# A change to a kernel

A Trainium2 kernel in raw Bass. Each change is traced through the code before it is run; then its result is given, and at the end why.

## The inputs

From the reference program:

~~~python
kernel_name = 'mk_decoder_preln_d2_seqx_r4_66f58d'
~~~

The reference program's inputs, by name, type and shape:

~~~text
x: float32 [8, 512, 256]
ctx_1024: float32 [8, 512, 256]
mask_BxS2_bf1: bool [8, 512]
L0_attn_q_w: float32 [256, 256]
L0_attn_q_b: float32 [256]
L0_attn_k_w: float32 [256, 256]
L0_attn_k_b: float32 [256]
L0_attn_v_w: float32 [256, 256]
L0_attn_v_b: float32 [256]
L0_attn_pk_w: float32 [256, 256]
L0_attn_pk_b: float32 [256]
L0_attn_pv_w: float32 [256, 256]
L0_attn_pv_b: float32 [256]
L0_xattn_W_q: float32 [256, 256]
L0_xattn_W_kv: float32 [256, 512]
L0_xattn_W_c: float32 [256, 256]
L0_ffn_w_gate: float32 [1024, 256]
L0_ffn_w_up: float32 [1024, 256]
L0_ffn_w_down: float32 [256, 1024]
L1_attn_W_qkv: float32 [256, 3072]
L1_attn_W_out: float32 [1024, 256]
L1_xattn_Wq: float32 [256, 256]
L1_xattn_bq: float32 [256]
L1_xattn_Wk: float32 [256, 256]
L1_xattn_bk: float32 [256]
L1_xattn_Wv: float32 [256, 256]
L1_xattn_bv: float32 [256]
L1_xattn_Wo: float32 [256, 256]
L1_xattn_bo: float32 [256]
L1_ffn_router_W: float32 [256, 8]
L1_ffn_router_b: float32 [8]
L1_ffn_W1: float32 [8, 256, 1024]
L1_ffn_b1: float32 [8, 1024]
L1_ffn_W2: float32 [8, 1024, 256]
L1_ffn_b2: float32 [8, 256]
~~~

## The kernel

This version passes the check below. Parts that the changes do not touch are left out, as marked.

~~~python
from contextlib import ExitStack
import numpy as np
import concourse.bass as bass
from concourse import mybir
F32 = mybir.dt.float32
BF16 = mybir.dt.bfloat16
F32R = mybir.dt.float32r
I32 = mybir.dt.int32
U32 = mybir.dt.uint32
U8 = mybir.dt.uint8
ALU = mybir.AluOpType
ACT = mybir.ActivationFunctionType
AX = mybir.AxisListType
P = 128
B, T, C = 8, 512, 256
NT = T // P
KC = C // P
NX = B * NT
H = 16
EPS = 1e-5
MASKED = -1e9
NEG = -1e30
class Loop:
    def __init__(self, sem, per, before=0):
        self.sem, self.per, self.before = sem, per, before
# ... lines 26 to 36 left out
class Space:
    def __init__(self, nc, ctx, name):
        self.nc, self.ctx, self.name, self.sems = nc, ctx, name, []
    def sb(self, name, shape, dt=F32):
        return self.ctx.enter_context(self.nc.sbuf_tensor(f"{self.name}_{name}", shape, dt))
    def ps(self, name, shape, dt=F32):
        return self.ctx.enter_context(self.nc.psum_tensor(f"{self.name}_{name}", shape, dt))
# ... lines 44 to 91 left out
def spread_attention(nc, name, x_mem, consts, wq_d, wk_d, wv_d, wo_d, ctx_d, rope, mask_d):
    D, R, PAIRS, GROUPS = 16, 2, H // 2, H // 4
# ... lines 94 to 97 left out
    NQK = 4
# ... lines 99 to 102 left out
    at = {}
    for b in range(B):
# ... lines 105 to 130 left out
        for m, ts in enumerate(((-14.4, -12.8), (1.6, 3.2))):
            for part, t in enumerate(ts):
                at[("v", b, m, part)] = o + t
        for c, t in enumerate((24.9, 39.2)):
            at[("back", b, c)] = o + t
# ... lines 136 to 150 stand in the diff
    last_part = {"qk": KC - 1, "v": 1, "out": 1}
    def in_order(kinds, when=lambda st: at[st]):
        return sorted((st for st in at if st[0] in kinds), key=when)
    def counted(steps):
        return {st: n + 1 for n, st in enumerate(steps)}
    def finishing(steps):
        return [st for st in steps if st[0] not in last_part or st[3] == last_part[st[0]]]
    RINGED = ("norm", "qk", "rot", "v", "turn", "back", "out", "mt")
    BY_ACT = ("norm", "qk", "v", "back", "value")
    ACT_DMA = [("stack", 0, 0, 3), ("mdma", 0, 0)]
    pe_steps = in_order(RINGED + ("max", "exact", "value"))
# ... lines 162 to 171 left out
    for n, st in enumerate(pe_steps):
        if st[0] in ("max", "exact"):
# ... lines 174 to 182 left out
    for st in pe_steps:
        if st[0] in ("max", "exact"):
            slot[st] = len(seen) % SLOTS
            reused[st] = seen[-SLOTS] if len(seen) >= SLOTS else None
            seen.append(st)
# ... lines 188 to 208 stand in the diff
            pt_slot[st], pt_freed[st] = pt_free.pop(0)
# ... lines 210 to 213 left out
    with ExitStack() as ctx:
# ... lines 215 to 217 left out
        wq, wk, wv, wo = (s.sb(n, [P, KC, H * D]) for n in ("wq", "wk", "wv", "wo"))
        cos, sin, turnm = s.sb("cos", [P, T]), s.sb("sin", [P, T]), s.sb("turnm", [P, P])
        rows, rsin = s.sb("rows", [P, 2, T]), s.sb("rsin", [P, 2, T])
        parts = s.sb("parts", [P, NQK, 2, T], F32R)
        qs, ks = s.sb("qs", [P, PAIRS, T], F32R), s.sb("ks", [P, PAIRS, T], F32R)
        ones = s.sb("ones", [2, T], F32R)
        nmax = s.sb("nmax", [P, 2, 4, 2 * NT])
# ... lines 225 to 227 left out
        Oraw, O, OT = s.sb("Oraw", [P, 2, T]), s.sb("O", [P, NT, C]), s.sb("OT", [P, KC, T])
# ... lines 229 to 231 left out
        m8, mall, m8r = s.sb("m8", [P, B, T], U8), s.sb("mall", [P, T], BF16), s.sb("m8r", [B, T], U8)
        qmask, kmask = s.sb("qmask", [B, T], F32R), s.sb("kmask", [B, T], F32R)
        S = s.ps("S", [P, SLOTS, R, 512])
        W = s.ps("W", [P, BANKS, 512])
        s_load, s_set, s_pad, s_qmask, s_init = s.sem("load"), s.sem("set"), s.sem("pad"), s.sem("qmask"), s.sem("init")
        s_early, s_ones, s_mask, s_wv, s_stack_act, s_mrow_act = (s.sem(n) for n in ("early", "ones", "mask", "wv_in", "stack_act", "mrow_act"))
        s_wk, s_wq, s_rot, s_m8, s_lows = (s.sem(n) for n in ("wk_in", "wq_in", "rot_in", "m8_in", "lows_in"))
        s_ctx = [s.sem(f"ctx{n}") for n in range(2)]
        s_stack, s_mrow = [s.sem(f"stack{g}") for g in range(GROUPS)], [s.sem(f"mrow{g}") for g in range(GROUPS)]
        s_full, s_act, s_dve = s.sem("full"), s.sem("by_act"), s.sem("by_dve")
        s_guarded, s_maxed, s_scored, s_exped, s_valued = (s.sem(n) for n in ("guarded", "maxed", "scored", "exped", "valued"))
        s_stat, s_root, s_htok, s_high, s_mhi, s_inv = (s.sem(n) for n in ("stat", "root", "htok", "high", "mhi", "inv"))
        s_rope, s_mall = s.sem("rope"), s.sem("mall")
        NDMA, FEWER = 16 * 16, 4 * 16
        ROPE = 4
        def roped(eng, b, n, short=0):
            if (b, n) == (0, 0):
                eng.wait_ge(s_early, ROPE - short)
# ... lines 250 to 270 stand in the diff
                for e in range(2):
                    eng.dma_start(qs[64 * r + QROWS + e:64 * r + QROWS + e + 1, 2 * g:2 * g + 2, :].bitcast(F32),
                                  mrow[32 * e + 8 * r:32 * e + 8 * r + 8, g % 2, :].bitcast(F32)).then_inc(sem, 16)
        def pe_program(pe):
# ... lines 275 to 290 left out
            for st in pe_steps:
# ... lines 292 to 388 left out
                elif kind == "v":
# ... lines 390 to 396 left out
                                      start=(kc == 0), stop=(kc == KC - 1))
# ... lines 398 to 405 stand in the diff
                if kind == "exact":
# ... lines 407 to 439 left out
                elif kind == "high":
# ... lines 441 to 444 left out
                    act.copy(parts[:, n, 0, :], rows[:, n % 2, :]).then_inc(s_high, 1)
                elif kind == "v":
                    act.wait_ge(s_full, nth_full[st])
                    if b >= 2:
# ... lines 449 to 456 stand in the diff
                elif kind == "back":
# ... lines 458 to 461 left out
        def dve_program(dve):
            for st in dve_steps:
                kind, b, n = st[:3]
                src = W[:, bank[first_part(st)], :] if first_part(st) in bank else None
                if kind == "max":
# ... lines 467 to 473 left out
                    dve.tensor_reduce(nmax[:, g % 2, 0:R, n % PER_G], S[:, slot[st], :, :], AX.X, ALU.max, negate=True).then_inc(s_maxed, 1)
                elif kind == "stat":
# ... lines 476 to 478 left out
                    if n == NT - 1:
# ... lines 480 to 491 stand in the diff
                    dve.wait_ge(s_mhi, nth_mhi[st])
# ... lines 493 to 495 left out
                    dve.scalar_tensor_tensor(out=mrow[:, n % 2, :], in0=mhi[:, :].bitcast(F32), scalar=lows[:, 0:1], in1=src[0:64, 0:P],
                                             op0=ALU.mult, op1=ALU.add).then_inc(s_dve, 1)
# ... lines 498 to 533 left out
        def pool_program(pool):
# ... lines 535 to 540 left out
            for st in pool_steps:
                kind, b, n = st[:3]
                if kind == "root":
# ... lines 544 to 549 left out
                    pool.wait_ge(s_root, 4 * b + 2)
# ... lines 551 to 568 stand in the diff
                            pool.wait_ge(s_early, ROPE)
                        pool.tensor_copy(mall[:, :], m8[:, b, :]).then_inc(s_mall, 1)
                    if n % 2 == 0:
                        pool.wait_ge(s_mall, b + 1)
                        pool.tensor_tensor(row, row, mall[:, :], ALU.mult).then_inc(s_rope, 1)
                    else:
                        pool.sem_inc(s_rope, 1)
                    pool.wait_ge(s_high, nth_high[("high", b, n)])
                    if b:
                        for g in (n // 2 * 2, n // 2 * 2 + 1):
# ... lines 579 to 589 stand in the diff
            sp.wait_ge(s_init, 4)
            for r in range(R):
                sp.dma_start(ks[64 * r + QROWS:64 * r + MROWS, :, :].bitcast(F32),
                             ones[:, :].bitcast(F32).unsqueeze(1).to_broadcast([2, PAIRS, T])).then_inc(s_ones, 16)
                for stack, row in ((qs, qmask), (ks, kmask)):
                    sp.dma_start(stack[64 * r + 3 * D:64 * r + 3 * D + 1, :, :].bitcast(F32),
                                 row[0:1, :].bitcast(F32).unsqueeze(1).to_broadcast([1, PAIRS, T])).then_inc(s_mask, 16)
            for st in sp_steps:
                kind, b, n = st[:3]
                if kind == "ctx":
                    if b == 0:
                        continue
# ... lines 602 to 604 left out
                elif kind == "stack":
# ... lines 606 to 613 stand in the diff
                                     row[b:b + 1, :].bitcast(F32).unsqueeze(1).to_broadcast([1, 2, T])).then_inc(s_stack[g], 16)
                elif kind == "mdma":
                    sp.wait_ge(s_dve, nth_dve[("mt", b, n)])
# ... lines 617 to 634 left out
def window_attention(nc, name, x_mem, consts, wq_d, wk_d, wv_d, wo_d, ctx_d, rope, bias_d):
    D, R, PAIRS, GROUPS = 16, 2, H // 2, H // 4
# ... lines 637 to 641 left out
    NQK = 4
# ... lines 643 to 645 left out
    scale = float(D) ** -0.5
# ... lines 647 to 654 stand in the diff
        for i in range(NT):
            at[("stat", b, i)] = o - 35.4 + i
        at[("root", b, 0)] = o - 31.0
        at[("htok", b, 0)] = o - 29.0
        at[("norm", b, 0)] = o - 25.3
# ... lines 660 to 683 left out
        for c, t in enumerate((18.7, 26.7)):
            at[("back", b, c)] = o + t
# ... lines 686 to 700 stand in the diff
    last_part = {"qk": KC - 1, "v": 1, "out": 1}
    def in_order(kinds, when=lambda st: at[st]):
        return sorted((st for st in at if st[0] in kinds), key=when)
# ... lines 704 to 707 left out
    RINGED = ("norm", "qk", "rot", "v", "turn", "back", "out", "mt", "fix")
    BY_ACT = ("norm", "qk", "v", "back", "value")
    ACT_DMA = [("stack", 0, 0, 3), ("mdma", 0, 0)]
    COVERS = ("cover_max", "cover_exact")
    pe_steps = in_order(RINGED + COVERS + ("max", "exact", "value"))
# ... lines 713 to 722 left out
    for n, st in enumerate(pe_steps):
        if st[0] in COVERS + ("max", "exact"):
# ... lines 725 to 733 left out
    for st in pe_steps:
        if st[0] in COVERS:
# ... lines 736 to 738 left out
            seen.append(st)
# ... lines 740 to 750 stand in the diff
    nth_high = counted([st for st in act_steps if st[0] == "high"])
    nth_mhi = counted([st for st in act_steps if st[0] == "mt"])
    nth_turn = counted([st for st in dve_steps if st[0] == "turn"])
# ... lines 754 to 760 stand in the diff
            pt_slot[st], pt_freed[st] = pt_free.pop(0)
# ... lines 762 to 766 left out
    with ExitStack() as ctx:
# ... lines 768 to 770 left out
        wq, wk, wv, wo = (s.sb(n, [P, KC, H * D]) for n in ("wq", "wk", "wv", "wo"))
        cos, sin, turnm = s.sb("cos", [P, T]), s.sb("sin", [P, T]), s.sb("turnm", [P, P])
        rows, rsin = s.sb("rows", [P, 2, T]), s.sb("rsin", [P, 2, T])
        parts = s.sb("parts", [P, NQK, 2, T], F32R)
        qs, ks = s.sb("qs", [P, PAIRS, T], F32R), s.sb("ks", [P, PAIRS, T], F32R)
        ones = s.sb("ones", [2, T], F32R)
        nmax = s.sb("nmax", [P, 2, 4, 2 * NT])
        mhi, mrow, lows = s.sb("mhi", [64, P], F32R), s.sb("mrow", [64, 2, P], F32R), s.sb("lows", [64, 1])
        PT = s.sb("PT", [P, PTS, R, T])
        V = s.sb("V", [P, 2, NT, H, 2 * D])
        Oraw, O, OT = s.sb("Oraw", [P, 2, T]), s.sb("O", [P, NT, C]), s.sb("OT", [P, KC, T])
        rinv = s.sb("rinv", [P, NT, 4])
        stats, mv, rstd, half, eps = s.sb("stats", [P, NT, 6]), s.sb("mv", [P, NT, 2]), s.sb("rstd", [P, NT]), s.sb("half", [P, NT]), s.sb("eps", [P, NT])
        minus, shift = s.sb("minus", [P, NT]), s.sb("shift", [P, NT])
        bqk, bqs, bv = s.sb("bqk", [P, 2 * KC]), s.sb("bqs", [P, KC]), s.sb("bv", [P, KC])
        bvs, bo = s.sb("bvs", [P, KC, P]), s.sb("bo", [P, C])
        band = s.sb("band", [P, 2, 4, 2 * P], BF16)
        band32 = PT[:, 0:2, :, :].rearrange("p h r (i c) -> p h (r i) c", i=2)
        S = s.ps("S", [P, SLOTS, R, 512])
        W = s.ps("W", [P, BANKS, 512])
        s_load, s_set, s_pad, s_ones, s_init = s.sem("load"), s.sem("set"), s.sem("pad"), s.sem("ones"), s.sem("init")
        s_early, s_wv, s_stack_act, s_mrow_act = (s.sem(n) for n in ("early", "wv_in", "stack_act", "mrow_act"))
        s_wk, s_wq, s_rot, s_lows, s_bqk, s_bo = (s.sem(n) for n in ("wk_in", "wq_in", "rot_in", "lows_in", "bqk_in", "bo_in"))
        s_band, s_cast, s_bqs, s_wide, s_bias = s.sem("band_in"), s.sem("cast"), s.sem("bqs"), s.sem("wide"), s.sem("bias")
        s_ctx = [s.sem(f"ctx{n}") for n in range(2)]
        s_stack, s_mrow = [s.sem(f"stack{g}") for g in range(GROUPS)], [s.sem(f"mrow{g}") for g in range(GROUPS)]
        s_full, s_act, s_dve = s.sem("full"), s.sem("by_act"), s.sem("by_dve")
        s_guarded, s_maxed, s_scored, s_exped, s_valued = (s.sem(n) for n in ("guarded", "maxed", "scored", "exped", "valued"))
        s_stat, s_root, s_htok, s_high, s_mhi, s_inv = (s.sem(n) for n in ("stat", "root", "htok", "high", "mhi", "inv"))
        s_rope = s.sem("rope")
        NDMA, FEWER = 12 * 16, 0
        ROPE = 3
        def roped(eng, b, n, short=0):
            if (b, n) == (0, 0):
                eng.wait_ge(s_early, ROPE - short)
# ... lines 806 to 826 stand in the diff
                for e in range(2):
                    eng.dma_start(qs[64 * r + QROWS + e:64 * r + QROWS + e + 1, 2 * g:2 * g + 2, :].bitcast(F32),
                                  mrow[32 * e + 8 * r:32 * e + 8 * r + 8, g % 2, :].bitcast(F32)).then_inc(sem, 16)
        def pe_program(pe):
# ... lines 831 to 846 left out
            for st in pe_steps:
                kind, b, n = st[:3]
                if kind in COVERS:
                    t = unit(n)[1] + (kind == "cover_exact")
                    if st == pe_steps[0]:
                        pe.wait_ge(s_cast, 1)
                    dst = free_slot((kind[6:], b, n))
                    for r in range(R):
                        rows_r = slice(HALF * r, HALF * r + HALF)
                        for h in range(2):
                            pe.matmul(dst[HALF * h:HALF * h + HALF, r, :], ident_bf[rows_r, rows_r],
                                      band[rows_r, h, t:t + 2, :].rearrange("p i c -> p (i c)"), start=True, stop=False, skip_group_check=True)
# ... lines 859 to 971 left out
                elif kind == "v":
# ... lines 973 to 980 left out
                    if part == 1:
# ... lines 982 to 989 stand in the diff
                if kind == "exact":
# ... lines 991 to 993 left out
                    else:
                        act.wait_ge(s_cast, 1)
# ... lines 996 to 1019 left out
                elif kind == "qk":
                    act.wait_ge(s_full, nth_full[st])
                    before = ("rope", b, n - 2) if n >= 2 else ("rope", b - 1, n + 2)
# ... lines 1023 to 1029 stand in the diff
                    act.activation(rows[:, n % 2, :], src, ACT.Identity, bias=bqk[:, KC + c:KC + c + 1] if n % 2 else bqs[:, c:c + 1],
                                   scale=1.0 if n % 2 else scale).then_inc(s_act, 1)
                elif kind == "high":
                    roped(act, b, n, 1)
# ... lines 1034 to 1036 left out
                    act.copy(parts[:, n, 0, :], rows[:, n % 2, :]).then_inc(s_high, 1)
                elif kind == "v":
                    act.wait_ge(s_full, nth_full[st])
                    if b >= 2:
# ... lines 1041 to 1048 stand in the diff
                elif kind == "back":
# ... lines 1050 to 1053 left out
        def dve_program(dve):
            for st in dve_steps:
                kind, b, n = st[:3]
                src = W[:, bank[first_part(st)], :] if first_part(st) in bank else None
                if kind == "max":
# ... lines 1059 to 1062 left out
                    if b == 0 and n == 0:
                        dve.wait_ge(s_init, 1)
                    dve.wait_ge(s_guarded, nth_max[st])
                    p, t = unit(n)
                    n0 = p % 2 * NT + 2 * t
# ... lines 1068 to 1074 stand in the diff
                    dve.tensor_tensor(bo[:, :], src[:, 0:C], bo[:, :], ALU.add).then_inc(s_dve, 1)
                elif kind == "stat":
                    if b and n == 0:
                        dve.wait_ge(s_root, 4 * b)
                    dve.bn_stats(stats[:, n, :], x_mem[:, NT + b * NT + n, :]).then_inc(s_stat, 1)
                    if n == NT - 1:
# ... lines 1081 to 1091 stand in the diff
                    dve.wait_ge(s_mhi, nth_mhi[st])
# ... lines 1093 to 1095 left out
                    dve.scalar_tensor_tensor(out=mrow[:, n % 2, :], in0=mhi[:, :].bitcast(F32), scalar=lows[:, 0:1], in1=src[0:64, 0:P],
                                             op0=ALU.mult, op1=ALU.add).then_inc(s_dve, 1)
# ... lines 1098 to 1134 left out
        def pool_program(pool):
# ... lines 1136 to 1141 left out
            for st in pool_steps:
# ... lines 1143 to 1154 left out
                elif kind == "bias":
                    pool.wait_ge(s_htok, NT * (b + 1))
                    pool.wait_ge(s_dve, nth_dve[("fix", 0, 0)])
                    xt = x_mem[:, NT + b * NT:NT + (b + 1) * NT, :]
                    pool.tensor_tensor(xt, xt, bo[:, :].unsqueeze(1).to_broadcast([P, NT, C]), ALU.add).then_inc(s_bias, 1)
                else:
                    row, base = rows[:, n % 2, :], ROPE * (nth_rope[st] - 1)
# ... lines 1162 to 1171 stand in the diff
                        for g in (n // 2 * 2, n // 2 * 2 + 1):
                            stacked(pool, b - 1, g)
                    pool.tensor_tensor(parts[:, n, 1, :], row, parts[:, n, 0, :].bitcast(F32), ALU.subtract).then_inc(s_rope, 1)
        def sp_program(sp):
# ... lines 1176 to 1189 stand in the diff
            for r in range(R):
                sp.dma_start(ks[HALF * r + QROWS:HALF * r + MROWS, :, :].bitcast(F32),
                             ones[:, :].bitcast(F32).unsqueeze(1).to_broadcast([2, PAIRS, T])).then_inc(s_ones, 16)
            for st in sp_steps:
# ... lines 1194 to 1200 left out
                elif kind == "stack":
# ... lines 1202 to 1209 stand in the diff
        with nc.Block() as block:
# ... lines 1211 to 1226 left out
def self_attention(nc, x_mem, consts, wq_d, wk_d, wv_d, wo_d):
    D = 64
# ... lines 1229 to 1274 left out
    RINGED = ("q", "k", "v", "norm", "mt", "sum", "out")
# ... lines 1276 to 1281 left out
    for kind in ("exact", "max", "av", "sum"):
        counted[kind] = lambda k, kind=kind: k == kind
    class Pass:
        def __init__(self, which, prev=None):
# ... lines 1286 to 1295 left out
    first, last = Pass("first", whole), Pass("last", whole)
# ... lines 1297 to 1300 left out
        wq, wk, wv = (s.sb(n, [P, KC, H * D], F32R) for n in ("wq", "wk", "wv"))
# ... lines 1302 to 1305 left out
        nmax = s.sb("nmax", [P, NT, P])
        mrow = s.sb("mrow", [P, T], F32R)
        ones_r, ones = s.sb("ones_r", [P, P], F32R), s.sb("ones", [P, D])
# ... lines 1309 to 1319 left out
        s_load, s_set, s_cast, s_low = s.sem("load"), s.sem("set"), s.sem("cast"), s.sem("low")
# ... lines 1321 to 1595 left out
    def __init__(self, s, tensor, banks, steps, drained_by, before=None):
        self.tensor, self.banks, self.steps = tensor, banks, steps
        self.before = before or self
# ... lines 1599 to 1602 left out
        for st, e in zip(steps, self.who):
# ... lines 1604 to 1619 left out
    def wait_full(self, eng, it, st, iterations=0):
        self.full.wait(eng, it, self.place[st] + 1 + iterations * self.full.per)
    def wait_drained(self, eng, it, st, iterations=0):
# ... lines 1623 to 1625 left out
BAND = LOOKBACK + P
# ... lines 1627 to 1653 left out
        bias, shift, phrase = s.sb("bias", [P, 2, BAND]), s.sb("shift", [P, BAND]), s.sb("phrase", [P, BAND])
# ... lines 1655 to 1659 left out
        pair, epair, nmax = s.sb("pair", [P, NT, 2]), s.sb("epair", [P, NT, 2]), s.sb("nmax", [P, NT])
# ... lines 1661 to 1675 left out
        s_stat = Loop(s.sem("stat"), 2 * NT)
# ... lines 1677 to 1894 left out
INNER = 1024
# ... lines 1896 to 1915 left out
        wq = {n: s.sb("wq_" + n, [P, 2 * INNER], BF16) for n in names}
        part, mean, winv = s.sb("part", [P, 3]), s.sb("mean", [P, 3]), s.sb("winv", [P, 3])
        ones = s.sb("ones", [P, P])
# ... lines 1919 to 1942 left out
        s_stat = Loop(s.sem("stat"), 2 * NT)
# ... lines 1944 to 2201 left out
        later32, later, ones = s.sb("later32", [P, P]), s.sb("later", [P, P], BF16), s.sb("ones", [P, P], BF16)
# ... lines 2203 to 2205 left out
        row = s.sb("row", [P, NX])
# ... lines 2207 to 2375 left out
    s_turned, s_moved, s_first, s_act, s_dve, s_second, s_y = (s.sem(n) for n in ("turned", "moved", "first", "by_act", "by_dve", "second", "y"))
# ... lines 2377 to 2504 left out
def build(nc, a, outs, phases=("band", "cross0", "ffn", "self", "cross1", "moe")):
    with ExitStack() as ctx:
# ... lines 2507 to 2538 left out
            self_attention(nc, x_mem, consts, a["L1_attn_W_q"], a["L1_attn_W_k"], a["L1_attn_W_v"], a["L1_attn_W_out"])
        if "cross1" in phases:
            window_attention(nc, "cross1", x_mem, consts, a["L1_xattn_WqT"], a["L1_xattn_WkT"], a["L1_xattn_WvT"], a["L1_xattn_WoT"],
                             a["ctx_T"], (a["cos1"], a["sin1"], a["turn1"]),
                             (a["L1_xattn_bq"], a["L1_xattn_bk"], a["L1_xattn_bv"], a["L1_xattn_bo"]))
        if "moe" in phases:
            mixture(nc, x_all, consts, a, outs)
        else:
# ... lines 2547 to 2551 left out
def rotation_tables():
    D = C // H
# ... lines 2554 to 2570 left out
def spread_order():
    D = C // H
# ... lines 2573 to 2591 left out
        last = p - 1
# ... lines 2593 to 2604 left out
def laid_out(inputs):
# ... lines 2606 to 2618 left out
    qkv = a["L1_attn_W_qkv"].reshape(C, -1, 3)
    for n, name in enumerate("qkv"):
        m[f"L1_attn_W_{name}"] = qkv[:, :, n]
    m["L1_attn_W_out"] = a["L1_attn_W_out"]
    for n in "qkvo":
        order = spread if n in "qk" else slice(None)
        m[f"L1_xattn_W{n}T"] = a[f"L1_xattn_W{n}"].T[:, order]
        m[f"L1_xattn_b{n}"] = a[f"L1_xattn_b{n}"][order]
    for n in ("router_W", "router_b", "W1", "b1", "W2", "b2"):
        m[f"L1_ffn_{n}"] = a[f"L1_ffn_{n}"]
    m["L1_ffn_W1"] = m["L1_ffn_W1"].reshape(-1, KC, P, D_FF).transpose(0, 2, 1, 3)
    return {k: np.ascontiguousarray(v) for k, v in m.items()}
# ... lines 2631 to 2642 left out
~~~

## The check

Each version is built for the chip and then run in the instruction-level simulator with its race detector on. The run must end, and the outputs must be finite and agree with the reference within bounds. A version can fail by a data race, a semaphore race, a deadlock, NaN or inf, wrong values, a read of memory that it has not written, or a refusal by the build. The simulator fills memory that was never written with NaN and refuses most reads of bytes that still belong to an earlier tile.

## Change 1, to the kernel above

~~~diff
--- before.py
+++ after.py
@@ -136,15 +136,21 @@
         for m, ts in enumerate(((41.6, 42.0), (43.2, 43.25))):
             for part, t in enumerate(ts):
                 at[("out", b, m, part)] = o + t
-    start = {("htok", 0, 0): -29.2, ("norm", 0, 0): -28.0, ("norm", 0, 1): -27.9,
-             ("rot", 0, 1): -29.0, ("rope", 0, 1): -28.9, ("high", 0, 1): -27.6,
-             ("cosine", 0, 0): -27.3, ("rot", 0, 0): -27.0, ("rope", 0, 0): -26.65, ("high", 0, 0): -26.9,
-             ("rot", 0, 3): -26.4, ("rope", 0, 3): -26.0, ("high", 0, 3): -25.8,
-             ("rot", 0, 2): -25.5, ("rope", 0, 2): -25.4, ("high", 0, 2): -25.0}
-    for n, t in ((1, -30.0), (0, -27.5), (3, -27.2), (2, -26.3)):
+    start = {("root", 0, 0): -31.5, ("htok", 0, 0): -31.1, ("root", 1, 0): -31.0, ("htok", 1, 0): -28.3,
+             ("init", 0, 0): -31.4, ("cosine", 0, 0): -29.65,
+             ("rot", 0, 1): -29.5, ("rope", 0, 1): -29.6, ("high", 0, 1): -29.15,
+             ("rot", 0, 0): -29.4, ("rope", 0, 0): -29.0, ("high", 0, 0): -29.0,
+             ("rot", 0, 3): -28.2, ("rope", 0, 3): -28.0, ("high", 0, 3): -27.8,
+             ("rot", 0, 2): -27.7, ("rope", 0, 2): -27.5, ("high", 0, 2): -26.5, ("mall", 0, 0): -30.95, ("cast", 0, 0): -30.9}
+    for c in range(KC):
+        start[("norm", 0, c)] = -30.9 + 0.1 * c
+    for i in range(NT):
+        start[("stat", 0, i)] = -40.0 + i
+        start[("stat", 1, i)] = -31.2 + 0.05 * i
+    for n, t in ((1, -30.0), (0, -29.8), (3, -28.8), (2, -28.0)):
         for part in range(KC):
             start[("qk", 0, n, part)] = t + 0.1 * part
-    for m, t in enumerate((-29.5, -28.5)):
+    for m, t in enumerate((-29.2, -28.5)):
         for part in range(2):
             start[("v", 0, m, part)] = t + 0.1 * part
     at.update(start)
@@ -188,21 +194,21 @@
     def soon(st, lag):
         return min(at[st] + lag, next_use.get(st, 1e9) - 0.01)
     act_steps = in_order(("exact", "htok", "high", "mt") + BY_ACT)
-    act_steps = sorted(act_steps + ACT_DMA, key=lambda st: -26.5 if st[0] == "stack" else at[st])
+    act_steps = sorted(act_steps + ACT_DMA, key=lambda st: -28.95 if st[0] == "stack" else at[st])
     act_steps = [st for st in act_steps if st in finishing(act_steps) and (st[0] != "value" or st[3] == NT - 1)]
     dve_kinds = ("rot", "turn", "out", "mt")
     dve_steps = finishing(in_order(("max", "stat") + dve_kinds, lambda st: soon(st, 0.3) if st[0] in dve_kinds else at[st]))
-    dve_steps = sorted(dve_steps + [("cosine", 0, 0), ("rope", 0, 0)],
+    dve_steps = sorted(dve_steps + [("cosine", 0, 0), ("rope", 0, 0), ("init", 0, 0), ("cast", 0, 0)],
                        key=lambda st: soon(st, 0.3) if st[0] in dve_kinds else at[st])
     nth_act = counted([st for st in act_steps if st[0] in BY_ACT])
     nth_dve = counted([st for st in dve_steps if st[0] in dve_kinds])
     nth_high = counted([st for st in act_steps if st[0] == "high"])
     nth_mhi = counted([st for st in act_steps if st[0] == "mt"])
     nth_turn = counted([st for st in dve_steps if st[0] == "turn"])
-    pool_steps = in_order(("root", "rope"))
+    pool_steps = in_order(("root", "rope", "mall"))
     pool_steps.remove(("rope", 0, 0))
     nth_rope = counted([st for st in pool_steps if st[0] == "rope"])
-    sp_steps = [st for st in in_order(("ctx", "stack", "mdma")) if st not in ACT_DMA]
+    sp_steps = [st for st in in_order(("ctx", "stack", "mdma")) if st not in ACT_DMA + [("stack", 0, 0, 1)]]
     pt_slot, pt_freed, pt_free = {}, {}, [(n, None) for n in range(PTS)]
     for st in pe_steps:
         if st[0] == "exact":
@@ -250,21 +256,22 @@
             else:
                 eng.wait_ge(s_rope, ROPE * nth_rope[("rope", b, n)] - short)
         def stacked(eng, b, g):
-            eng.wait_ge(s_stack[g], NDMA * (b + 1) - FEWER - (3 * 16 if g == 0 else 0))
+            eng.wait_ge(s_stack[g], NDMA * (b + 1) - FEWER - (4 * 16 if g == 0 else 0))
             if b == 0 and g == 0:
-                eng.wait_ge(s_stack_act, 3 * 16)
+                eng.wait_ge(s_stack_act, 4 * 16)
         def rows_in(eng, b, g):
             if (b, g) == (0, 0):
                 eng.wait_ge(s_mrow_act, 64)
             else:
                 eng.wait_ge(s_mrow[g], 64 * (b + (g > 0)))
-        def stack_dmas(eng, st, sem):
-            g, (which, r) = st[2], ((1, 0), (1, 1), (0, 0), (0, 1))[st[3]]
+        def stack_dmas(eng, g, which, r, parts_of, sem):
             qk = g // 2 * 2 + which
             stack = (qs, ks)[which]
             pair = slice(2 * g, 2 * g + 2)
             from_ = slice(64 * (g % 2) + 32 * r, 64 * (g % 2) + 32 * r + 32)
             for j, e in enumerate((0, 0, 1) if which else (0, 1, 0)):
+                if e not in parts_of:
+                    continue
                 eng.dma_start(stack[64 * r + j * D:64 * r + (j + 1) * D, pair, :].bitcast(F32), parts[from_, qk, e, :].bitcast(F32)).then_inc(sem, 16)
         def maxima_dmas(eng, g, sem):
             for r in range(R):
@@ -398,8 +405,8 @@
                     if part == 1:
                         m.then_inc(s_full, 1)
         def act_program(act):
+            act.dma_start(wq[:, :, :], wq_d.rearrange("(k p) n -> p k n", p=P)).then_inc(s_wq, 16)
             act.dma_start(wv[:, :, :], wv_d.rearrange("(k p) n -> p k n", p=P)).then_inc(s_wv, 16)
-            act.dma_start(wq[:, :, :], wq_d.rearrange("(k p) n -> p k n", p=P)).then_inc(s_wq, 16)
             for st in act_steps:
                 kind, b, n = st[:3]
                 src = W[:, bank[first_part(st)], :] if first_part(st) in bank else None
@@ -449,8 +456,9 @@
                         act.wait_ge(s_valued, nth_value[("value", b - 2, GROUPS - 1, 2 * n + 1)])
                     act.copy(V[:, b % 2, 2 * n:2 * n + 2, :, 0:D], src.rearrange("p (i h d) -> p i h d", i=2, d=D)).then_inc(s_act, 1)
                 elif kind == "stack":
-                    roped(act, b, 0)
-                    stack_dmas(act, st, s_stack_act)
+                    act.wait_ge(s_high, nth_high[("high", b, 0)])
+                    for r in range(R):
+                        stack_dmas(act, 0, 0, r, (0,), s_stack_act)
                 elif kind == "mdma":
                     act.wait_ge(s_dve, nth_dve[("mt", b, n)])
                     maxima_dmas(act, n, s_mrow_act)
@@ -480,12 +488,13 @@
                         dve.wait_ge(s_stat, 2 * NT * b + NT)
                         for i in range(NT):
                             dve.bn_aggr(mv[:, i, :], stats[:, i, :]).then_inc(s_stat, 1)
-                        if b == 0:
-                            dve.memset(nmax[:, :, :, :], 0.0).then_inc(s_init, 1)
-                            dve.memset(ones[:, :].bitcast(F32), 1.0).then_inc(s_init, 1)
-                            dve.wait_ge(s_qmask, 16)
-                            dve.tensor_copy(qmask[:, :], m8r[:, :]).then_inc(s_init, 1)
-                            dve.tensor_scalar(kmask[:, :], m8r[:, :], -MASKED, MASKED, ALU.mult, ALU.add).then_inc(s_init, 1)
+                elif kind == "init":
+                    dve.memset(nmax[:, :, :, :], 0.0).then_inc(s_init, 1)
+                    dve.memset(ones[:, :].bitcast(F32), 1.0).then_inc(s_init, 1)
+                elif kind == "cast":
+                    dve.wait_ge(s_qmask, 16)
+                    dve.tensor_copy(qmask[:, :], m8r[:, :]).then_inc(s_init, 1)
+                    dve.tensor_scalar(kmask[:, :], m8r[:, :], -MASKED, MASKED, ALU.mult, ALU.add).then_inc(s_init, 1)
                 elif kind == "mt":
                     if b == 0 and n == 0:
                         dve.wait_ge(s_lows, 16)
@@ -551,18 +560,24 @@
                     pool.tensor_tensor(shift[:, :], mv[:, :, 0], rstd[:, :], ALU.mult).then_inc(s_root, 1)
                     pool.wait_ge(s_root, 4 * b + 3)
                     pool.tensor_tensor(shift[:, :], shift[:, :], minus[:, :], ALU.mult).then_inc(s_root, 1)
-                    if b == 0:
-                        pool.wait_ge(s_m8, 16)
-                        pool.tensor_copy(mall[:, :], m8[:, b, :]).then_inc(s_mall, 1)
+                elif kind == "mall":
+                    pool.wait_ge(s_m8, 16)
+                    pool.tensor_copy(mall[:, :], m8[:, b, :]).then_inc(s_mall, 1)
                 else:
                     row, base = rows[:, n % 2, :], ROPE * (nth_rope[st] - 1)
                     if b == 0:
                         pool.wait_ge(s_rot, 48)
                     pool.wait_ge(s_act, nth_act[("qk", b, n, KC - 1)])
-                    pool.wait_ge(s_dve, nth_dve[("rot", b, n)])
-                    pool.tensor_tensor(row, row, cos[:, :], ALU.mult).then_inc(s_rope, 1)
+                    if (b, n) == (0, 1):
+                        turned = parts[:, n, 1, :].bitcast(F32)
+                    else:
+                        turned = row
+                        pool.wait_ge(s_dve, nth_dve[("rot", b, n)])
+                    pool.tensor_tensor(turned, row, cos[:, :], ALU.mult).then_inc(s_rope, 1)
                     pool.wait_ge(s_rope, base + 1)
-                    pool.tensor_tensor(row, row, rsin[:, n % 2, :], ALU.add).then_inc(s_rope, 1)
+                    if (b, n) == (0, 1):
+                        pool.wait_ge(s_dve, nth_dve[("rot", b, n)])
+                    pool.tensor_tensor(row, turned, rsin[:, n % 2, :], ALU.add).then_inc(s_rope, 1)
                     pool.wait_ge(s_rope, base + 2)
                     if n == 0:
                         if b == 1:
@@ -579,11 +594,11 @@
                             stacked(pool, b - 1, g)
                     pool.tensor_tensor(parts[:, n, 1, :], row, parts[:, n, 0, :].bitcast(F32), ALU.subtract).then_inc(s_rope, 1)
         def sp_program(sp):
+            sp.dma_start(m8r[:, :], mask_d).then_inc(s_qmask, 16)
             sp.dma_start(wk[:, :, :], wk_d.rearrange("(k p) n -> p k n", p=P)).then_inc(s_wk, 16)
             sp.dma_start(cT[:, 0, :, :], ctx_d[0].rearrange("(k p) t -> p k t", p=P)).then_inc(s_ctx[0], 16)
             for t, d in zip((turnm, sin, cos), rope[::-1]):
                 sp.dma_start(t[:, :], d).then_inc(s_rot, 16)
-            sp.dma_start(m8r[:, :], mask_d).then_inc(s_qmask, 16)
             sp.dma_start(m8[:, :, :], mask_d.unsqueeze(0).partition_broadcast(P)).then_inc(s_m8, 16)
             sp.dma_start(lows[:, :], consts["lows_d"]).then_inc(s_lows, 16)
             sp.dma_start(wo[:, :, :], wo_d.rearrange("(k p) n -> p k n", p=P)).then_inc(s_load, 16)
@@ -606,8 +621,18 @@
                     g, (which, r) = n, ((1, 0), (1, 1), (0, 0), (0, 1))[st[3]]
                     if b and st[3] == 0:
                         sp.wait_ge(s_scored, nth_exact[("exact", b - 1, PER_G * g + PER_G - 1)])
+                    if (b, g) == (0, 0):
+                        for e in range(2):
+                            if which and e == 0:
+                                sp.wait_ge(s_high, nth_high[("high", b, which)])
+                            elif e:
+                                roped(sp, b, which)
+                            for r in range(R):
+                                if which or e:
+                                    stack_dmas(sp, g, which, r, (e,), s_stack[g])
+                        continue
                     roped(sp, b, g // 2 * 2 + which)
-                    stack_dmas(sp, st, s_stack[g])
+                    stack_dmas(sp, g, which, r, (0, 1), s_stack[g])
                     if b:
                         stack, row = ((qs, qmask), (ks, kmask))[which]
                         sp.dma_start(stack[64 * r + 3 * D:64 * r + 3 * D + 1, 2 * g:2 * g + 2, :].bitcast(F32),
@@ -647,8 +672,8 @@
     def unit(u):
         return u // PER_G * 2 + u % 2, u // 2 % 2
     at = {}
-    at[("wide", 0, 0)] = -15.0
-    at[("fix", 0, 0)] = -14.0
+    at[("wide", 0, 0)] = -7.5
+    at[("fix", 0, 0)] = -2.5
     for b in range(B):
         o = UNITS * b
         at[("ctx", b, 0)] = o - 36.0
@@ -686,15 +711,21 @@
         for m, t in enumerate((27.4, 31.4)):
             for part in range(2):
                 at[("out", b, m, part)] = o + t + 0.3 * part
-    start = {("htok", 0, 0): -29.2, ("norm", 0, 0): -28.0, ("norm", 0, 1): -27.9,
-             ("rot", 0, 1): -29.0, ("rope", 0, 1): -28.9, ("high", 0, 1): -27.6,
-             ("cosine", 0, 0): -27.3, ("rot", 0, 0): -27.0, ("rope", 0, 0): -26.65, ("high", 0, 0): -26.9,
-             ("rot", 0, 3): -26.4, ("rope", 0, 3): -26.0, ("high", 0, 3): -25.8,
-             ("rot", 0, 2): -25.5, ("rope", 0, 2): -25.4, ("high", 0, 2): -25.0}
-    for n, t in ((1, -30.0), (0, -27.5), (3, -27.2), (2, -26.3)):
+    start = {("root", 0, 0): -31.5, ("htok", 0, 0): -31.1, ("root", 1, 0): -31.0, ("htok", 1, 0): -28.3,
+             ("init", 0, 0): -31.4, ("cosine", 0, 0): -29.65,
+             ("rot", 0, 1): -29.5, ("rope", 0, 1): -29.6, ("high", 0, 1): -29.15,
+             ("rot", 0, 0): -29.4, ("rope", 0, 0): -29.0, ("high", 0, 0): -29.0,
+             ("rot", 0, 3): -28.2, ("rope", 0, 3): -28.0, ("high", 0, 3): -27.8,
+             ("rot", 0, 2): -27.7, ("rope", 0, 2): -27.5, ("high", 0, 2): -26.5, ("cast", 0, 0): -28.9, ("bias", 0, 0): 2.0}
+    for c in range(KC):
+        start[("norm", 0, c)] = -30.9 + 0.1 * c
+    for i in range(NT):
+        start[("stat", 0, i)] = -40.0 + i
+        start[("stat", 1, i)] = -31.2 + 0.05 * i
+    for n, t in ((1, -30.0), (0, -29.8), (3, -28.8), (2, -28.0)):
         for part in range(KC):
             start[("qk", 0, n, part)] = t + 0.1 * part
-    for m, t in enumerate((-29.5, -28.5)):
+    for m, t in enumerate((-29.2, -28.5)):
         for part in range(2):
             start[("v", 0, m, part)] = t + 0.1 * part
     at.update(start)
@@ -740,11 +771,11 @@
     def soon(st, lag):
         return min(at[st] + lag, next_use.get(st, 1e9) - 0.01)
     act_steps = in_order(("exact", "htok", "high", "mt") + BY_ACT)
-    act_steps = sorted(act_steps + ACT_DMA, key=lambda st: -26.5 if st[0] == "stack" else at[st])
+    act_steps = sorted(act_steps + ACT_DMA, key=lambda st: -28.95 if st[0] == "stack" else at[st])
     act_steps = [st for st in act_steps if st in finishing(act_steps) and (st[0] != "value" or st[3] == NT - 1)]
     dve_kinds = ("rot", "turn", "out", "mt", "fix")
     dve_steps = finishing(in_order(("max", "stat", "wide") + dve_kinds, lambda st: soon(st, 0.3) if st[0] in dve_kinds else at[st]))
-    dve_steps = sorted(dve_steps + [("cosine", 0, 0), ("rope", 0, 0)],
+    dve_steps = sorted(dve_steps + [("cosine", 0, 0), ("rope", 0, 0), ("init", 0, 0), ("cast", 0, 0)],
                        key=lambda st: soon(st, 0.3) if st[0] in dve_kinds else at[st])
     nth_act = counted([st for st in act_steps if st[0] in BY_ACT])
     nth_dve = counted([st for st in dve_steps if st[0] in dve_kinds])
@@ -754,7 +785,7 @@
     pool_steps = in_order(("root", "rope", "bias"))
     pool_steps.remove(("rope", 0, 0))
     nth_rope = counted([st for st in pool_steps if st[0] == "rope"])
-    sp_steps = [st for st in in_order(("ctx", "stack", "mdma")) if st not in ACT_DMA]
+    sp_steps = [st for st in in_order(("ctx", "stack", "mdma")) if st not in ACT_DMA + [("stack", 0, 0, 1)]]
     pt_slot, pt_freed, pt_free = {}, {}, [(n, None) for n in range(PTS)]
     for st in pe_steps:
         if st[0] == "exact":
@@ -806,21 +837,22 @@
             else:
                 eng.wait_ge(s_rope, ROPE * nth_rope[("rope", b, n)] - short)
         def stacked(eng, b, g):
-            eng.wait_ge(s_stack[g], NDMA * (b + 1) - FEWER - (3 * 16 if g == 0 else 0))
+            eng.wait_ge(s_stack[g], NDMA * (b + 1) - FEWER - (4 * 16 if g == 0 else 0))
             if b == 0 and g == 0:
-                eng.wait_ge(s_stack_act, 3 * 16)
+                eng.wait_ge(s_stack_act, 4 * 16)
         def rows_in(eng, b, g):
             if (b, g) == (0, 0):
                 eng.wait_ge(s_mrow_act, 64)
             else:
                 eng.wait_ge(s_mrow[g], 64 * (b + (g > 0)))
-        def stack_dmas(eng, st, sem):
-            g, (which, r) = st[2], ((1, 0), (1, 1), (0, 0), (0, 1))[st[3]]
+        def stack_dmas(eng, g, which, r, parts_of, sem):
             qk = g // 2 * 2 + which
             stack = (qs, ks)[which]
             pair = slice(2 * g, 2 * g + 2)
             from_ = slice(64 * (g % 2) + 32 * r, 64 * (g % 2) + 32 * r + 32)
             for j, e in enumerate((0, 0, 1) if which else (0, 1, 0)):
+                if e not in parts_of:
+                    continue
                 eng.dma_start(stack[64 * r + j * D:64 * r + (j + 1) * D, pair, :].bitcast(F32), parts[from_, qk, e, :].bitcast(F32)).then_inc(sem, 16)
         def maxima_dmas(eng, g, sem):
             for r in range(R):
@@ -982,8 +1014,8 @@
                         m.then_inc(s_full, 1)
         act_qk = [st for st in act_steps if st[0] == "qk"]
         def act_program(act):
+            act.dma_start(wq[:, :, :], wq_d.rearrange("(k p) n -> p k n", p=P)).then_inc(s_wq, 16)
             act.dma_start(wv[:, :, :], wv_d.rearrange("(k p) n -> p k n", p=P)).then_inc(s_wv, 16)
-            act.dma_start(wq[:, :, :], wq_d.rearrange("(k p) n -> p k n", p=P)).then_inc(s_wq, 16)
             for st in act_steps:
                 kind, b, n = st[:3]
                 src = W[:, bank[first_part(st)], :] if first_part(st) in bank else None
@@ -1023,7 +1055,7 @@
                     if before in at:
                         roped(act, *before[1:])
                     if b == 0 and st == act_qk[0]:
-                        act.wait_ge(s_bqk, 64)
+                        act.wait_ge(s_bqk, 32)
                         act.activation(bqs[:, :], bqk[:, 0:KC], ACT.Identity, scale=scale).then_inc(s_bqs, 1)
                         act.wait_ge(s_bqs, 1)
                     c = n // 2
@@ -1041,8 +1073,9 @@
                         act.wait_ge(s_valued, nth_value[("value", b - 2, GROUPS - 1, 2 * n + 1)])
                     act.copy(V[:, b % 2, 2 * n:2 * n + 2, :, 0:D], src.rearrange("p (i h d) -> p i h d", i=2, d=D)).then_inc(s_act, 1)
                 elif kind == "stack":
-                    roped(act, b, 0)
-                    stack_dmas(act, st, s_stack_act)
+                    act.wait_ge(s_high, nth_high[("high", b, 0)])
+                    for r in range(R):
+                        stack_dmas(act, 0, 0, r, (0,), s_stack_act)
                 elif kind == "mdma":
                     act.wait_ge(s_dve, nth_dve[("mt", b, n)])
                     maxima_dmas(act, n, s_mrow_act)
@@ -1068,7 +1101,7 @@
                     dve.tensor_reduce(nmax[:, g % 2, 0:R, n0:n0 + 2], S[:, slot[st], :, :].rearrange("p r (i c) -> p r i c", i=2),
                                       AX.X, ALU.max, negate=True).then_inc(s_maxed, 1)
                 elif kind == "wide":
-                    dve.wait_ge(s_bo, 48)
+                    dve.wait_ge(s_bo, 32)
                     dve.tensor_copy(bvs[:, :, :], bv[:, :].unsqueeze(2).to_broadcast([P, KC, P])).then_inc(s_wide, 1)
                 elif kind == "fix":
                     dve.wait_ge(s_full, nth_full[st])
@@ -1081,11 +1114,12 @@
                         dve.wait_ge(s_stat, 2 * NT * b + NT)
                         for i in range(NT):
                             dve.bn_aggr(mv[:, i, :], stats[:, i, :]).then_inc(s_stat, 1)
-                        if b == 0:
-                            dve.memset(nmax[:, :, :, :], 0.0).then_inc(s_init, 1)
-                            dve.memset(ones[:, :].bitcast(F32), 1.0).then_inc(s_init, 1)
-                            dve.wait_ge(s_band, 16)
-                            dve.tensor_copy(band[:, :, :, :], band32).then_inc(s_cast, 1)
+                elif kind == "init":
+                    dve.memset(nmax[:, :, :, :], 0.0).then_inc(s_init, 1)
+                    dve.memset(ones[:, :].bitcast(F32), 1.0).then_inc(s_init, 1)
+                elif kind == "cast":
+                    dve.wait_ge(s_band, 16)
+                    dve.tensor_copy(band[:, :, :, :], band32).then_inc(s_cast, 1)
                 elif kind == "mt":
                     if b == 0 and n == 0:
                         dve.wait_ge(s_lows, 16)
@@ -1162,10 +1196,16 @@
                     if b == 0:
                         pool.wait_ge(s_rot, 48)
                     pool.wait_ge(s_act, nth_act[("qk", b, n, KC - 1)])
-                    pool.wait_ge(s_dve, nth_dve[("rot", b, n)])
-                    pool.tensor_tensor(row, row, cos[:, :], ALU.mult).then_inc(s_rope, 1)
+                    if (b, n) == (0, 1):
+                        turned = parts[:, n, 1, :].bitcast(F32)
+                    else:
+                        turned = row
+                        pool.wait_ge(s_dve, nth_dve[("rot", b, n)])
+                    pool.tensor_tensor(turned, row, cos[:, :], ALU.mult).then_inc(s_rope, 1)
                     pool.wait_ge(s_rope, base + 1)
-                    pool.tensor_tensor(row, row, rsin[:, n % 2, :], ALU.add).then_inc(s_rope, 1)
+                    if (b, n) == (0, 1):
+                        pool.wait_ge(s_dve, nth_dve[("rot", b, n)])
+                    pool.tensor_tensor(row, turned, rsin[:, n % 2, :], ALU.add).then_inc(s_rope, 1)
                     pool.wait_ge(s_rope, base + 2)
                     pool.wait_ge(s_high, nth_high[("high", b, n)])
                     if b:
@@ -1176,14 +1216,12 @@
             sp.dma_start(wk[:, :, :], wk_d.rearrange("(k p) n -> p k n", p=P)).then_inc(s_wk, 16)
             sp.dma_start(cT[:, 0, :, :], ctx_d[0].rearrange("(k p) t -> p k t", p=P)).then_inc(s_ctx[0], 16)
             for n, d in enumerate(bias_d[:2]):
-                for c in range(KC):
-                    sp.dma_start(bqk[:, n * KC + c:n * KC + c + 1], d[c * P:(c + 1) * P].unsqueeze(1)).then_inc(s_bqk, 16)
+                sp.dma_start(bqk[:, n * KC:(n + 1) * KC].unsqueeze(2), d.rearrange("(c p) -> p c", p=P).unsqueeze(2)).then_inc(s_bqk, 16)
             for t, d in zip((turnm, sin, cos), rope[::-1]):
                 sp.dma_start(t[:, :], d).then_inc(s_rot, 16)
             sp.dma_start(band32, consts["window_band"]).then_inc(s_band, 16)
             sp.dma_start(lows[:, :], consts["lows_d"]).then_inc(s_lows, 16)
-            for c in range(KC):
-                sp.dma_start(bv[:, c:c + 1], bias_d[2][c * P:(c + 1) * P].unsqueeze(1)).then_inc(s_bo, 16)
+            sp.dma_start(bv[:, :].unsqueeze(2), bias_d[2].rearrange("(c p) -> p c", p=P).unsqueeze(2)).then_inc(s_bo, 16)
             sp.dma_start(bo[:, :], bias_d[3].unsqueeze(0).partition_broadcast(P)).then_inc(s_bo, 16)
             sp.dma_start(wo[:, :, :], wo_d.rearrange("(k p) n -> p k n", p=P)).then_inc(s_load, 16)
             sp.wait_ge(s_init, 2)
@@ -1202,8 +1240,18 @@
                     g, (which, r) = n, ((1, 0), (1, 1), (0, 0), (0, 1))[st[3]]
                     if b and st[3] == 0:
                         sp.wait_ge(s_scored, nth_exact[("exact", b - 1, PER_G * g + PER_G - 1)])
+                    if (b, g) == (0, 0):
+                        for e in range(2):
+                            if which and e == 0:
+                                sp.wait_ge(s_high, nth_high[("high", b, which)])
+                            elif e:
+                                roped(sp, b, which)
+                            for r in range(R):
+                                if which or e:
+                                    stack_dmas(sp, g, which, r, (e,), s_stack[g])
+                        continue
                     roped(sp, b, g // 2 * 2 + which)
-                    stack_dmas(sp, st, s_stack[g])
+                    stack_dmas(sp, g, which, r, (0, 1), s_stack[g])
                 elif kind == "mdma":
                     sp.wait_ge(s_dve, nth_dve[("mt", b, n)])
                     maxima_dmas(sp, n, s_mrow[n])
~~~

### Trace

1. Hunks in order.
   - Spread times: new times for `root`/`htok`/`norm`/`stat` of b=0, some for b=1; new steps `init`, `cast`, `mall`.
   - Step lists: ACT's stack key becomes -28.95; DVE gains `init` and `cast`; Pool gains `mall`; SP drops `("stack",0,0,1)`.
   - `stacked` counts 4*16 where it had 3*16; `stack_dmas` gains `parts_of`.
   - ACT loads `wq` before `wv`. ACT's stack step waits on `s_high` and issues only part 0 of `qs`.
   - DVE's `s_init` writes become separate steps.
   - Pool: `mall` is its own step; `rope(0,1)` keeps its cosine product in `parts[:,1,1,:]`.
   - SP: the mask load goes first; the (0,0) stack is split by part.
   - Window: the same, plus later `wide`/`fix`/`bias`, `cast` at -28.9, `s_bqk` 64 to 32, `s_bo` 48 to 32, merged bias DMAs.

2. Do the stack counts add up? In `stack_dmas`, `which`=0 uses parts (0,1,0) and `which`=1 uses (0,0,1).
   - ACT, `which`=0, parts (0,), two r: 2*2 = 4 DMAs, so `s_stack_act` reaches 64 = 4*16.
   - SP keeps `st[3]` values 0 and 2. Value 0 gives `which`=1: e=0 issues 2 per r (4), e=1 issues 1 per r (2). Value 2 gives `which`=0: e=0 issues none, e=1 issues 2. The sum is 8, or 128.
   - Spread threshold at b=0: 256-64-64 = 128. At b=1: 512-128 = 384 = 128+256, since b=1 sends 12 stacks and 4 mask rows. At b=7: 2048-128 = 1920 = 128+7*256.
   - Window: 192-64 = 128, then 320 = 128+192.
   
   Every transfer of the group is in a full sum, and full sums are what the Trainium skill asks of DMA semaphores.

3. Is each source written before its DMA? Part 0 of `parts` is written by `act.copy(parts[:, n, 0, :] ...).then_inc(s_high, 1)`. ACT waits on `nth_high[("high",0,0)]`, with high(0,0) at -29.0 and stack at -28.95 on the same queue. SP waits on high(0,1) before e=0 of `ks`, and on `roped(sp,0,1)` or `roped(sp,0,0)` before e=1. The `continue` skips only the `if b:` mask row, which b=0 never sent. These sources are covered.

4. Does the early product in `rope(0,1)` race? The product reads `rows[:,1,:]` after the qk wait and writes `parts[:,1,1,:]`. PE's rot(0,1) also only reads the row. The add writes the row after `pool.wait_ge(s_dve, nth_dve[("rot", b, n)])`, so PE's read and the `rsin` write are finished. The add reads `turned` after `base + 1`. The final subtract overwrites `parts[:,1,1,:]` after `base + 2`. SP sends that part only after `roped`, the full ROPE count. The operands are in SBUF, legal for GpSimd, and the product is read back as F32 before the subtract writes the F32R view. No gap appears in either phase.

5. Do the new queue orders form a cycle?
   - DVE (rot carries lag 0.3): stat(0), init -31.4, stat(1) -31.2, [spread cast -30.9], cosine -29.65, rot(0,1) about -29.2, rot(0,0) about -29.1, rope(0,0) -29.0.
   - Pool: root(0) -31.5, root(1) -31.0, mall -30.95, rope(0,1) -29.6, rope(0,3) -28.0, rope(0,2) -27.5.
   - ACT: htok(0) -31.1, norms -30.9 and -30.8, qk1 -29.9, qk0 -29.7, high1 -29.15, v0 -29.1, high0 -29.0, stack, qk3 -28.7, htok(1) -28.3.
   - PE: norm, qk1, qk0, rot1, rot0, v0, qk3.
   
   stat(1) waits on `s_root` 4, which root(0) gives from batch 0's aggregates. The cosine product needs qk0, which ACT reaches first. high1 needs Pool's third increment, which needs rot1, which stands behind the cosine product on DVE. rope(0,0) needs high0, and high0 needs the early count less one. qk3 waits for rope(0,1), whose subtract needs high1, already issued. These edges all run forward.

6. Statistics of b=1: are `stats` and `mv` overwritten too soon? `dve.wait_ge(s_root, 4 * b)` holds until root(0) has read `mv`. `rstd` and `shift` are rewritten by root(1) while htok(0) may read them; the guard would be in the left-out root lines, so it is not guessed.

7. Initial values and masks. `s_init` still gets four increments in the same order in spread (nmax, ones, qmask, kmask), so `sp.wait_ge(s_init, 4)` is met. `s_qmask` is fed by SP's first DMA, ahead of that wait. In window, `sp.wait_ge(s_init, 2)` is met by the two memsets. `mall` for b=0 is written once after `s_m8`, and `pool.wait_ge(s_mall, b + 1)` keeps its meaning. The counts hold.

8. The merged bias DMAs. `bqk`: two DMAs, 32; `bv` and `bo`: 32. Shapes are [128,2,1] on both sides, with SBUF partitions in dim 0 and element (c p) going to column c, matching the former per-c slices. One-element descriptors are slow, yet few. DVE's `wide` and the ACT wait carry the new totals.

9. Window `cast` is the doubtful move. It goes from stat(0,3) to -28.9, behind cosine, both rots and rope(0,0), which need PE work. PE has `if st == pe_steps[0]: pe.wait_ge(s_cast, 1)` inside `kind in COVERS`. Were a cover PE's first step, PE would wait on DVE while DVE waited on qk: a cycle. Norm(0,0) now stands at -30.9, ahead of qk at -30.0. The cover times are in left-out lines.

10. Were the first cover late, would it be ordered after `cast`? The explicit wait is then not taken. rot(0,3) on DVE comes at about -27.9, after `cast`; a PE step that reuses its bank waits for DVE and so also for `cast`. Whether that happens before the first cover depends on BANKS and the cover times, not printed. ACT's first use of PT, which overlays `band32`, has `act.wait_ge(s_cast, 1)`.

11. `fix` at -2.5 follows `wide` at -7.5 on DVE, and Pool's bias(0) at 2.0 waits for `nth_dve[("fix", 0, 0)]`. The first out is at 27.4, so that chain runs forward.

12. Weighing: all printed counts agree, and the riskiest new access, the product in `parts[:,1,1,:]`, is closed by the moved rot wait and `base + 2`. The remaining doubt is the window cover against the later `cast`: a deadlock if a cover leads PE, a race if one comes early without its wait. No printed line places a cover there, so a pass is forecast with moderate confidence.

Verdict before the run: it passes the check (chance of passing: 66 in 100).

### Result

The version was refused by the build.

~~~text
ValueError: Your last dimension for in_L1_xattn_bq ap.ap=[[1, 128], [128, 2]] isn't contiguous! This results in O(n) DMAs for 1 element each. Fix or silence with `dma_start(..., allow_slow_non_contiguous=True)` or `with nc.allow_non_contiguous_dma(reason=...)`, which add [1, 1] padding
  line 2589, in build: window_attention(nc, "cross1", x_mem, consts, a["L1_xattn_WqT"], a["L1_xattn_WkT"], a["L1_xattn_WvT"], a["L1_xattn_WoT"],
  line 1271, in window_attention: @block.sync
  line 1273, in _: sp_program(sp)
  line 1219, in sp_program: sp.dma_start(bqk[:, n * KC:(n + 1) * KC].unsqueeze(2), d.rearrange("(c p) -> p c", p=P).unsqueeze(2)).then_inc(s_bqk, 16)
~~~

## Trying a fix

The build refuses the first merged bias load: for `in_L1_xattn_bq` the pattern is [[1, 128], [128, 2]], so each partition's two elements lie 128 apart in DRAM. `d.rearrange("(c p) -> p c", p=P)` makes that step from the flat bias, with P = 128 and KC = 2; the trailing `unsqueeze(2)` leaves no unit-step last dimension in the pattern that is tested. Step 8 took the one-element runs for merely slow. The bq line set it off; the same line serves bk, and the `bv` line has the same slip. A repair needs a contiguous last dimension, unless the slow form is allowed. Restoring the column loads and counts 64 and 48 would do, but laying q, k and v biases out as [P, KC] in `laid_out` keeps the merged DMAs.

~~~diff
--- before.py
+++ after.py
@@ -1217,10 +1217,10 @@
             sp.dma_start(cT[:, 0, :, :], ctx_d[0].rearrange("(k p) t -> p k t", p=P)).then_inc(s_ctx[0], 16)
             for n, d in enumerate(bias_d[:2]):
-                sp.dma_start(bqk[:, n * KC:(n + 1) * KC].unsqueeze(2), d.rearrange("(c p) -> p c", p=P).unsqueeze(2)).then_inc(s_bqk, 16)
+                sp.dma_start(bqk[:, n * KC:(n + 1) * KC], d).then_inc(s_bqk, 16)
             for t, d in zip((turnm, sin, cos), rope[::-1]):
                 sp.dma_start(t[:, :], d).then_inc(s_rot, 16)
             sp.dma_start(band32, consts["window_band"]).then_inc(s_band, 16)
             sp.dma_start(lows[:, :], consts["lows_d"]).then_inc(s_lows, 16)
-            sp.dma_start(bv[:, :].unsqueeze(2), bias_d[2].rearrange("(c p) -> p c", p=P).unsqueeze(2)).then_inc(s_bo, 16)
+            sp.dma_start(bv[:, :], bias_d[2]).then_inc(s_bo, 16)
             sp.dma_start(bo[:, :], bias_d[3].unsqueeze(0).partition_broadcast(P)).then_inc(s_bo, 16)
             sp.dma_start(wo[:, :, :], wo_d.rearrange("(k p) n -> p k n", p=P)).then_inc(s_load, 16)
@@ -2672,5 +2672,6 @@
         order = spread if n in "qk" else slice(None)
         m[f"L1_xattn_W{n}T"] = a[f"L1_xattn_W{n}"].T[:, order]
-        m[f"L1_xattn_b{n}"] = a[f"L1_xattn_b{n}"][order]
+        bias = a[f"L1_xattn_b{n}"][order]
+        m[f"L1_xattn_b{n}"] = bias if n == "o" else bias.reshape(KC, P).T
     for n in ("router_W", "router_b", "W1", "b1", "W2", "b2"):
         m[f"L1_ffn_{n}"] = a[f"L1_ffn_{n}"]
~~~

Element (p, c) of the new layout is bias c * 128 + p, the value the old column loads placed there, and each partition reads two adjacent elements. The waits of 32 still count two DMAs each, and `bo` stays flat. The new layout passes only if the input declarations follow the shapes from `laid_out`, which is likely. A hidden fault could be the late window `cast` against the first cover, so the forecast is moderate. Chance of passing: 66 in 100.

The patched version failed with a data race.

~~~text
RaceCondition: Single-core race (core 0)
READ(cross1_band) without proper synchronization with prior op WRITE(cross1_band) which is DVE instruction #2338, but this READ is only synchronized with DVE instructions through #2337.
Prior Instruction I-17127 : DVE TensorCopy wait:S[cross1_band_in]>=16 out=[dt.bfloat16@cross1_band_set:[[2048, 128], [1, 2048]]] in=[dt.float32@cross1_PT_set:[[8192, 128], [1, 2048]]]  update:S[cross1_cast]++1
Current Instruction I-12159 :  PE Matmult out=[dt.float32@cross1_S_set:[[2048, 64], [1, 512]]] in=[dt.bfloat16@cross1_band_set:[[2048, 64], [1, 512]], dt.bfloat16@all_ident_bf_set:[[128, 64], [1, 64]]] start_tensor_calc=True stop_tensor_calc=False tile_size=(64, 64) tile_position=(0, 0) 
~~~

### A second try, on top of the first

The refusal is gone: the merged bias loads now build, and a second fault that it hid shows, the one step 10 left open. PE's Matmult reads `cross1_band` knowing DVE only through instruction #2337, while DVE's TensorCopy #2338 writes it from `cross1_PT`. The line that set it off is `("cast", 0, 0): -28.9`, which moved the copy from the end of batch 0's statistics. `pe.wait_ge(s_cast, 1)` runs only when a cover is `pe_steps[0]`; the error shows that no cover waited on `s_cast` ahead of this read, so PE likely starts with another step. A repair needs the wait at the first cover of `pe_steps`, wherever it stands. Moving `cast` back could order the copy too, but would undo part of the change and tie safety to queue times.

~~~diff
--- before.py
+++ after.py
@@ -881,5 +881,5 @@
                 if kind in COVERS:
                     t = unit(n)[1] + (kind == "cover_exact")
-                    if st == pe_steps[0]:
+                    if st == [c for c in pe_steps if c[0] in COVERS][0]:
                         pe.wait_ge(s_cast, 1)
                     dst = free_slot((kind[6:], b, n))
~~~

`s_cast` rises once, when the copy completes, so the first cover follows it, and later covers follow in PE order. A cycle is unlikely: PE was already ordered behind #2337, and #2338 then needs only `s_band`, whose load SP issues before its first printed wait. What remains is a fault that this race hid, in the shifted `fix` and `bias` steps or the batch 1 statistics, whose guards are partly left out. Chance of passing: 78 in 100.

The patched version passed the check.

The pass confirms both causes: the [P, KC] bias layout builds, and the wait at the first cover ends the race without a deadlock; the patched version was not run on a chip. The patch cures the faults, not just the messages. The guess that the input declarations follow `laid_out` held. The race shows that PE starts with a step other than a cover: a cover at `pe_steps[0]` would have waited on `s_cast` before every later read of `band` on PE. No run tested the `bv` hunk alone.

## Why change 1 failed

The first rule is the builder's own, from the message: in a raw Bass kernel like this one, the last dimension of a DMA's pattern must be contiguous unless the slow form is allowed. The DMA page of the Trainium skill says that such a pattern lowers to one descriptor per element and should be rearranged. The old loop met the rule, because each transfer put one run of 128 elements into one column.

The second rule is that engines run independently, as the architecture page of the Trainium skill says, so a PE read of what DVE wrote needs an edge to that write. Before the change, the copy ended batch 0's statistics on DVE, and covers could be ordered behind it through later DVE work that PE waited for, even without a wait on `s_cast`. At its new key, PE's knowledge of DVE stopped one instruction short of the copy. An order inherited from queue positions need not survive moving the step; an explicit wait that always runs does.

On a chip. The build refuses this version, so no program exists and nothing reaches a chip.

The trace in hindsight. Step 8 missed the refusal. It matched shapes, [128,2,1] on both sides, and let the descriptors go: "One-element descriptors are slow, yet few." The `unsqueeze(2)` on both sides and the old per-column loop were hints that a contiguity check stood there. Step 12 leaves a refusal by the build out of the remaining doubts.

Step 9 doubted the move of `cast`, and steps 10 and 12 named the second fault before it showed: a cover that does not lead PE skips the explicit wait and may come before `cast`. The first patched version raced exactly there. The doubt was sound, but "No printed line places a cover there" was taken as a reason to forecast a pass; a wait that depends on `pe_steps[0]` deserved more weight once norm moved to -30.9.

Step 5's "third increment" for high1 does not hold in the window phase, where `ROPE = 3` and `roped(act, b, n, 1)` wait for the second; the order it argues for is the same. Step 3's "skips only" is too narrow: the `continue` also skips the general `roped` and `stack_dmas` calls, which the split replaces, so no transfer is lost.

To carry over. When a change merges per-column DMAs into one rearranged DMA, write out the [step, count] list of the DRAM side: in raw Bass, as here, a last real dimension with a step above 1 is refused by this builder unless explicitly allowed, and a trailing `unsqueeze` did not get past the check here. When a change moves a producer later in its queue, find the wait of its first consumer, and check that it still runs if another step comes first.
